# Masked cross-attention followed by a top-two mixture-of-experts layer

A Trainium2 kernel in raw Bass, and a series of changes to it. Each change is traced through the code, then its result is given.

A sweep over 64 tiles of 128 tokens runs layer norm, masked attention against a per-tile context, a second layer norm and router logits, each stage working at its own offset in `range(B + 8)` ticks. Every four tiles the vector engine picks two experts per token and computes a destination row for each, and the gpsimd engine scatters the rows of `xe` to `x1_rows`, grouped by first expert. A table of block starts and expert offsets is then built, and `NQ` = 71 blocks per pass go through the gated expert network, first from `x1_rows` to `z_rows`, then from `z_rows` to the output. Rings such as `x_sb`, `cc_sb`, `bi` and `bo` and two-deep buffers are reused under counting semaphores. No engine is ordered against another, nor a same-engine read after a write, except by these waits.

## The inputs

The reference program's inputs, by name, type and shape:

~~~text
x: float32 [64, 128, 512]
ctx_2048: float32 [64, 128, 512]
mask_BxS2_bk0: bool [64, 128]
L0_ffn_G: float32 [512, 8]
L0_ffn_gate_w: float32 [8, 64, 512]
L0_ffn_up_w: float32 [8, 64, 512]
L0_ffn_down_w: float32 [8, 512, 64]
L0_ffn_lora_A: float32 [8, 16, 512]
L0_ffn_lora_B: float32 [8, 512, 16]
~~~

## The kernel

This version passes the check below.

~~~python
from contextlib import ExitStack
import numpy as np
import concourse.bass as bass
from concourse import mybir
F32 = mybir.dt.float32
BF16 = mybir.dt.bfloat16
I32 = mybir.dt.int32
U32 = mybir.dt.uint32
U8 = mybir.dt.uint8
ALU = mybir.AluOpType
ACT = mybir.ActivationFunctionType
AX = mybir.AxisListType
B, S, D = 64, 128, 512
P = 128
KD = D // P
E, FE, R = 8, 64, 16
TOK = B * S
EPS = 1e-5
BIG = 1e30
SCALE = 1.0 / np.sqrt(float(D))
TB = 4
NB = B // TB
REGION = TOK + 2 * P
NOWHERE = E // 2 * REGION
ROWS = NOWHERE + P
SKIP = 1 << 20
XW, MEAN, RSTD, W1, ROW1, W2, ROW2, TOKEN = 520, 512, 513, 514, 515, 516, 517, 518
ZW, H_AT, META = 1028, D, 2 * D
NMETA = 3
NQ = TOK // P + E - 1
GU = 2 * FE + R
KG = FE + R
WE = KD * GU + D
TICKS = 2 * (NQ + 2)
RX, RC, RE = 9, 4, 16
RI, RO = 4, 6
IDENT, BEFORE, BASE, SIGN, BLOCK0, STEP, IOTA, UPTO, PART, IDS = 0, 128, 256, 264, 272, 280, 288, 296, 360, 361
NCONST = IDS + TB
def xattn_moe(nc, x, cc, mask, wd, g, consts, out):
    with ExitStack() as stack:
        def sb(name, shape, dt=F32):
            return stack.enter_context(nc.sbuf_tensor(name, [P] + shape, dt))
        def sem(name):
            return stack.enter_context(nc.semaphore(name))
        def bank(name):
            return stack.enter_context(nc.psum_tensor(name, [P, 512], F32))
        banks = [bank(f"bank{i}") for i in range(8)]
        xT_ps, sc_ps, pT_ps, h2T_ps = banks[0], banks[1], banks[2], banks[5]
        rd_ps, rt_ps = banks[3:5], banks[6:8]
        hT_ps, gu_ps, gT_ps, y_ps = banks[0:2], banks[2:4], banks[4], banks[5:7]
        wd_sb = sb("wd_sb", [E, WE])
        wd_flat = wd_sb[:].rearrange("p e f -> p (e f)")
        g_sb = sb("g_sb", [KD, E])
        const_sb = sb("const_sb", [NCONST])
        ident = const_sb[:, IDENT:IDENT + P]
        before, ones = sb("before", [P], BF16), sb("ones", [P], BF16)
        nhalf, nhalf4 = sb("nhalf", [1]), sb("nhalf4", [TB])
        pad = sb("pad", [ZW])
        x_sb = sb("x_sb", [RX, D])
        cc_sb = sb("cc_sb", [RC, 2, D])
        mask_sb = sb("mask_sb", [B, S], U8)
        bias, valid, offset = sb("bias", [TB, S]), sb("valid", [B]), sb("offset", [TB])
        st1, mv1, var1, rstd1 = sb("st1", [2, 6]), sb("mv1", [2, TB, 2]), sb("var1", [TB]), sb("rstd1", [2, TB])
        xn, xnT = sb("xn", [2, D]), sb("xnT", [2, KD, P])
        masked, rowmin = sb("masked", [2, S]), sb("rowmin", [2, 1])
        prob, rowsum, rinv = sb("prob", [2, S]), sb("rowsum", [2, 1]), sb("rinv", [2, 1])
        pT = sb("pT", [2, S])
        xe = sb("xe", [RE, XW])
        st2, var2 = sb("st2", [2, 6]), sb("var2", [2, 1])
        h2, h2T = sb("h2", [2, D]), sb("h2T", [2, KD, P])
        top, which = sb("top", [TB, E]), sb("which", [TB, E], U32)
        lexp, lsum, linv = sb("lexp", [TB, E]), sb("lsum", [TB]), sb("linv", [TB])
        hot = sb("hot", [2, TB + 1, 2 * E], BF16)
        place = sb("place", [TB, 2, E])
        counts, blocks = sb("counts", [2, E], I32), sb("blocks", [2, E], I32)
        ends2, ends, past = sb("ends2", [2, E, E]), sb("ends", [2, E]), sb("past", [2, E])
        begins, first_row = sb("begins", [2, E]), sb("first_row", [2, E + 1])
        jump, jumps = sb("jump", [2, E]), sb("jumps", [2])
        expert, table = sb("expert", [2]), sb("table", [4])
        table_i, fill_i = sb("table_i", [4, P], I32), sb("fill_i", [2 * E], I32)
        bi, bo = sb("bi", [RI, ZW]), sb("bo", [RO, ZW])
        hT = sb("hT", [2, KD, P])
        th, t1, gg, ggT = sb("th", [2, FE]), sb("t1", [2, KG]), sb("gg", [2, KG]), sb("ggT", [2, P])
        x1_rows = nc.dram_tensor("x1_rows", (ROWS, XW), F32).ap()
        z_rows = nc.dram_tensor("z_rows", (ROWS, ZW), F32).ap()
        out_rows = out.rearrange("b s d -> (b s) d")
        x_loaded = [sem(f"x_loaded{i}") for i in range(RX)]
        cc_loaded = [sem(f"cc_loaded{i}") for i in range(RC)]
        const_loaded, g_loaded, wd_loaded = map(sem, ("const_loaded", "g_loaded", "wd_loaded"))
        mask_loaded = [sem(f"mask_loaded{i}") for i in range(4)]
        set_up, pad_set, before_ready = sem("set_up"), sem("pad_set"), sem("before_ready")
        st1_done, mv1_ready, rstd1_step, xn_ready = map(sem, ("st1_done", "mv1_ready", "rstd1_step", "xn_ready"))
        xT_done, xnT_ready, scores_done = map(sem, ("xT_done", "xnT_ready", "scores_done"))
        valid_ready, offset_ready, bias_ready = sem("valid_ready"), sem("offset_ready"), sem("bias_ready")
        masked_ready, prob_ready, rinv_ready = map(sem, ("masked_ready", "prob_ready", "rinv_ready"))
        pT_done, pT_ready, readout_done, x1_ready = map(sem, ("pT_done", "pT_ready", "readout_done", "x1_ready"))
        st2_done, mv2_ready, rstd2_step, h2_ready = map(sem, ("st2_done", "mv2_ready", "rstd2_step", "h2_ready"))
        h2T_done, h2T_ready, logits_done = map(sem, ("h2T_done", "h2T_ready", "logits_done"))
        top_ready, which_ready, gap_ready, lexp_ready, hot_ready = map(sem, ("top_ready", "which_ready", "gap_ready", "lexp_ready", "hot_ready"))
        lsum_ready, linv_ready, count_done, place_step, row_ready, seen_ready = map(
            sem, ("lsum_ready", "linv_ready", "count_done", "place_step", "row_ready", "seen_ready"))
        x1_scattered = [sem(f"x1_scattered{i}") for i in range(RE // TB)]
        total_done, tab_step, table_ready, tabT_done, tabT_ready, fill_ready = map(
            sem, ("total_done", "tab_step", "table_ready", "tabT_done", "tabT_ready", "fill_ready"))
        padded1, padded2 = sem("padded1"), sem("padded2")
        block_loaded = [sem(f"block_loaded{i}") for i in range(RI)]
        block_stored = [sem(f"block_stored{i}") for i in range(RO)]
        h_ready, hT_done, hT_ready, gu_done, th_ready, t1_ready, gg_ready, ggT_done, ggT_ready, y_done, meta_ready, z_ready = map(
            sem, ("h_ready", "hT_done", "hT_ready", "gu_done", "th_ready", "t1_ready", "gg_ready", "ggT_done", "ggT_ready",
                  "y_done", "meta_ready", "z_ready"))
        def stored_before(q, s):
            return 16 * len(range(s, q, RO))
        def in_tick(t, stage):
            k, q = divmod(t - stage, NQ + 2)
            return k * NQ + q if 0 <= k < 2 and q < NQ else None
        block = stack.enter_context(nc.Block())
        @block.sync
        def _(sp):
            def load_x(n):
                if n >= RX:
                    sp.wait_ge(x1_ready, n - RX + 1)
                sp.dma_start(x_sb[:, n % RX, :], x[n]).then_inc(x_loaded[n % RX], 16)
            def load_cc(n):
                if n >= RC:
                    sp.wait_ge(readout_done, n - RC + 1)
                sp.dma_start(cc_sb[:, n % RC, :, :], cc[n]).then_inc(cc_loaded[n % RC], 16)
            load_x(0)
            load_x(1)
            load_x(2)
            load_x(3)
            sp.dma_start(const_sb[:], consts).then_inc(const_loaded, 16)
            load_cc(0)
            for m in range(4):
                n = B // 4
                sp.dma_start(mask_sb[:, m * n:(m + 1) * n, :], mask[m * n:(m + 1) * n].partition_broadcast(P)).then_inc(mask_loaded[m], 16)
                if m == 0:
                    load_x(4)
                    load_cc(1)
                    sp.dma_start(g_sb[:], g).then_inc(g_loaded, 16)
            load_x(5)
            load_cc(2)
            load_x(6)
            load_cc(3)
            load_x(7)
            load_x(8)
            for n in range(4, B):
                load_cc(n)
                if n + 5 < B:
                    load_x(n + 5)
                if n % 2 == 0 and n // 2 - 2 < E:
                    e = n // 2 - 2
                    sp.dma_start(wd_sb[:, e, :], wd[:, e, :]).then_inc(wd_loaded, 16)
            def fill(rows, width, k, filled):
                for e in range(E):
                    at = sp.value_load(fill_i[0:1, k * E + e:k * E + e + 1], min_val=0, max_val=NOWHERE - P)
                    sp.dma_start(rows[bass.ds(at, P), :], pad[:, 0:width]).then_inc(filled, 16)
                sp.dma_start(rows[NOWHERE:NOWHERE + P, :], pad[:, 0:width]).then_inc(filled, 16)
            def load_block(q, rows, width):
                k, at = divmod(q, NQ)
                first = sp.value_load(table_i[0:1, 2 + k, at:at + 1], min_val=0, max_val=NOWHERE)
                if q >= RI:
                    sp.wait_ge(z_ready, q - RI + 1)
                sp.dma_start(bi[:, q % RI, 0:width], rows[bass.ds(first, P), :]).then_inc(block_loaded[q % RI], 16)
            sp.wait_ge(pad_set, 2)
            sp.wait_ge(fill_ready, 1)
            fill(x1_rows, XW, 0, padded1)
            sp.wait_ge(tabT_ready, 1)
            for i in range(RE // TB):
                sp.wait_ge(x1_scattered[i], 16 * RE * (B // RE) // (RE // TB))
            sp.wait_ge(padded1, 16 * (E + 1))
            for q in range(NQ):
                load_block(q, x1_rows, XW)
                if q == 3:
                    fill(z_rows, ZW, 1, padded2)
            sp.wait_ge(padded2, 16 * (E + 1))
            for s in range(RO):
                sp.wait_ge(block_stored[s], stored_before(NQ, s))
            for q in range(NQ, 2 * NQ):
                load_block(q, z_rows, ZW)
            for s in range(RO):
                sp.wait_ge(block_stored[s], stored_before(2 * NQ, s))
        @block.tensor
        def _(pe):
            def turn_x(n):
                pe.wait_ge(xn_ready, n + 1)
                if n >= 1:
                    pe.wait_ge(xnT_ready, n)
                for k in range(KD):
                    mm = pe.transpose(xT_ps[:, k * P:(k + 1) * P], xn[:, n % 2, k * P:(k + 1) * P], ident)
                mm.then_inc(xT_done, 1)
            def scores(n):
                pe.wait_ge(xnT_ready, n + 1)
                pe.wait_ge(cc_loaded[n % RC], 16 * (n // RC + 1))
                if n >= 1:
                    pe.wait_ge(masked_ready, n)
                for k in range(KD):
                    mm = pe.matmul(sc_ps[:, 0:S], xnT[:, n % 2, k, :], cc_sb[:, n % RC, 1, k * S:(k + 1) * S], start=(k == 0), stop=(k == KD - 1))
                mm.then_inc(scores_done, 1)
            def turn_prob(n):
                pe.wait_ge(prob_ready, n + 1)
                if n >= 1:
                    pe.wait_ge(pT_ready, n)
                pe.transpose(pT_ps[:, 0:S], prob[:, n % 2, :], ident).then_inc(pT_done, 1)
            def readout(n):
                pe.wait_ge(pT_ready, n + 1)
                if n >= 2:
                    pe.wait_ge(x1_ready, n - 1)
                pe.matmul(rd_ps[n % 2][:], pT[:, n % 2, :], cc_sb[:, n % RC, 0, :], start=True, stop=True).then_inc(readout_done, 1)
            def turn_h2(n):
                pe.wait_ge(h2_ready, n + 1)
                if n >= 1:
                    pe.wait_ge(h2T_ready, n)
                for k in range(KD):
                    mm = pe.transpose(h2T_ps[:, k * P:(k + 1) * P], h2[:, n % 2, k * P:(k + 1) * P], ident)
                mm.then_inc(h2T_done, 1)
            def logits(n):
                m, b = divmod(n, TB)
                pe.wait_ge(h2T_ready, n + 1)
                if n == 0:
                    pe.wait_ge(g_loaded, 16)
                if b == 0 and m >= 2:
                    pe.wait_ge(place_step, 3 * (m - 2) + 1)
                for k in range(KD):
                    mm = pe.matmul(rt_ps[m % 2][:, b * E:(b + 1) * E], h2T[:, n % 2, k, :], g_sb[:, k, :], start=(k == 0), stop=(k == KD - 1))
                mm.then_inc(logits_done, 1)
            def rank(m):
                i, width = m % 2, 2 * E
                counted = rt_ps[i][:, 64:64 + TB * width]
                pe.wait_ge(hot_ready, m + 1)
                pe.wait_ge(seen_ready, m + 1)
                if m == 0:
                    pe.wait_ge(before_ready, 1)
                chosen = hot[:, i, 0:TB, :].rearrange("p b f -> p (b f)")
                pe.matmul(counted, before[:], chosen, start=True, stop=False)
                for back in range(1, TB):
                    pe.matmul(counted[:, back * width:], ones[:], chosen[:, 0:(TB - back) * width], start=False, stop=False)
                pe.matmul(counted, ones[:], hot[:, i, TB:TB + 1, :].broadcast_to([P, TB, width]), start=False, stop=True).then_inc(count_done, 1)
            pe.wait_ge(const_loaded, 16)
            for t in range(B + 8):
                if t < B:
                    turn_x(t)
                if 0 <= t - 4 < B:
                    logits(t - 4)
                if t >= 9 and (t - 9) % TB == 0 and (t - 9) // TB < NB:
                    rank((t - 9) // TB)
                if 0 <= t - 1 < B:
                    turn_prob(t - 1)
                if t < B:
                    scores(t)
                if 0 <= t - 3 < B:
                    turn_h2(t - 3)
                if 0 <= t - 1 < B:
                    readout(t - 1)
            pe.wait_ge(seen_ready, NB + 1)
            pe.matmul(rt_ps[NB % 2][:, 0:2 * E], ones[:], hot[:, NB % 2, TB, :], start=True, stop=True).then_inc(total_done, 1)
            pe.wait_ge(table_ready, 1)
            for k in range(4):
                mm = pe.matmul(rt_ps[1][0:1, k * P:(k + 1) * P], table[:, k:k + 1], ident, start=True, stop=True)
            mm.then_inc(tabT_done, 1)
            def turn_h(q):
                if q < NQ:
                    pe.wait_ge(h_ready, q + 1)
                    h = bo[:, q % RO, H_AT:H_AT + D]
                else:
                    pe.wait_ge(block_loaded[q % RI], 16 * (q // RI + 1))
                    h = bi[:, q % RI, H_AT:H_AT + D]
                if q >= 2:
                    pe.wait_ge(hT_ready, q - 1)
                for k in range(KD):
                    mm = pe.transpose(hT_ps[q % 2][:, k * P:(k + 1) * P], h[:, k * P:(k + 1) * P], ident)
                mm.then_inc(hT_done, 1)
            def expert_at(q):
                k, at = divmod(q, NQ)
                return pe.value_load(table_i[0:1, k, at:at + 1], min_val=0, max_val=(E - 1) * WE)
            def gate_up(q, at):
                pe.wait_ge(hT_ready, q + 1)
                if q >= 2:
                    pe.wait_ge(gg_ready, q - 1)
                for k in range(KD):
                    mm = pe.matmul(gu_ps[q % 2][:, 0:GU], hT[:, q % 2, k, :], wd_flat[:, bass.ds(at + k * GU, GU)], start=(k == 0), stop=(k == KD - 1))
                mm.then_inc(gu_done, 1)
            def turn_gated(q):
                pe.wait_ge(gg_ready, q + 1)
                if q >= 1:
                    pe.wait_ge(ggT_ready, q)
                pe.transpose(gT_ps[0:KG, 0:P], gg[:, q % 2, :], ident).then_inc(ggT_done, 1)
            def down(q, at):
                pe.wait_ge(ggT_ready, q + 1)
                if q >= 2:
                    pe.wait_ge(z_ready, q - 1)
                pe.matmul(y_ps[q % 2][:], ggT[0:KG, q % 2, :], wd_flat[0:KG, bass.ds(at + KD * GU, D)], start=True, stop=True).then_inc(y_done, 1)
            pe.wait_ge(tabT_ready, 1)
            pe.wait_ge(wd_loaded, 16 * E)
            experts = {}
            for t in range(TICKS):
                turn, into, back = in_tick(t, 0), in_tick(t, 1), in_tick(t, 2)
                if turn is not None:
                    experts[turn] = expert_at(turn)
                if back is not None:
                    turn_gated(back)
                if turn is not None:
                    turn_h(turn)
                if into is not None:
                    gate_up(into, experts[into])
                if back is not None:
                    down(back, experts.pop(back))
        @block.scalar
        def _(act):
            def keep_xT(n):
                act.wait_ge(xT_done, n + 1)
                if n >= 2:
                    act.wait_ge(scores_done, n - 1)
                act.copy(xnT[:, n % 2, :, :], xT_ps[:].rearrange("p (k s) -> p k s", k=KD)).then_inc(xnT_ready, 1)
            def keep_pT(n):
                act.wait_ge(pT_done, n + 1)
                if n >= 2:
                    act.wait_ge(readout_done, n - 1)
                act.activation(pT[:, n % 2, :], pT_ps[:, 0:S], ACT.Copy, scale=valid[:, n:n + 1]).then_inc(pT_ready, 1)
            def keep_h2T(n):
                act.wait_ge(h2T_done, n + 1)
                if n >= 2:
                    act.wait_ge(logits_done, n - 1)
                act.copy(h2T[:, n % 2, :, :], h2T_ps[:].rearrange("p (k s) -> p k s", k=KD)).then_inc(h2T_ready, 1)
            def mask_bias(m):
                act.wait_ge(offset_ready, m + 1)
                if m >= 1:
                    act.wait_ge(masked_ready, TB * m)
                for b in range(TB):
                    copy = act.activation(bias[:, b, :], mask_sb[:, TB * m + b, :], ACT.Identity, scale=BIG, bias=offset[:, b:b + 1])
                copy.then_inc(bias_ready, 1)
            def softmax_exp(n):
                act.wait_ge(masked_ready, n + 1)
                if n >= 2:
                    act.wait_ge(pT_done, n - 1)
                    act.wait_ge(rinv_ready, n - 1)
                act.activation(prob[:, n % 2, :], masked[:, n % 2, :], ACT.Exp, scale=-1.0, bias=rowmin[:, n % 2, :],
                               accum_out=rowsum[:, n % 2, :]).then_inc(prob_ready, 1)
            def router_exp(m):
                act.wait_ge(gap_ready, m + 1)
                act.activation(lexp[:], lexp[:], ACT.Exp).then_inc(lexp_ready, 1)
            act.wait_ge(const_loaded, 16)
            act.copy(before[:], const_sb[:, BEFORE:BEFORE + P]).then_inc(before_ready, 1)
            for t in range(B + 8):
                if t < B and t % TB == 0:
                    mask_bias(t // TB)
                if t < B:
                    keep_xT(t)
                if 0 <= t - 1 < B:
                    keep_pT(t - 1)
                if 0 <= t - 3 < B:
                    keep_h2T(t - 3)
                if t < B:
                    softmax_exp(t)
                if t >= 8 and (t - 8) % TB == 0 and (t - 8) // TB < NB:
                    router_exp((t - 8) // TB)
            act.wait_ge(tabT_done, 1)
            act.copy(table_i[0:1, :, :], rt_ps[1][0:1, :].rearrange("p (k q) -> p k q", k=4)).then_inc(tabT_ready, 1)
            def keep_hT(q):
                act.wait_ge(hT_done, q + 1)
                if q >= 2:
                    act.wait_ge(gu_done, q - 1)
                act.copy(hT[:, q % 2, :, :], hT_ps[q % 2][:].rearrange("p (k s) -> p k s", k=KD)).then_inc(hT_ready, 1)
            def half_tanh(q):
                act.wait_ge(gu_done, q + 1)
                if q >= 2:
                    act.wait_ge(t1_ready, q - 1)
                act.activation(th[:, q % 2, :], gu_ps[q % 2][:, 0:FE], ACT.Tanh, scale=0.5).then_inc(th_ready, 1)
            def keep_gated(q):
                act.wait_ge(ggT_done, q + 1)
                if q >= 2:
                    act.wait_ge(y_done, q - 1)
                act.copy(ggT[0:KG, q % 2, :], gT_ps[0:KG, 0:P]).then_inc(ggT_ready, 1)
            for t in range(TICKS):
                turn, into, back = in_tick(t, 0), in_tick(t, 1), in_tick(t, 2)
                if back is not None:
                    keep_gated(back)
                if turn is not None:
                    keep_hT(turn)
                if into is not None:
                    half_tanh(into)
        @block.vector
        def _(dve):
            def stats_x(n):
                m, b = divmod(n, TB)
                dve.wait_ge(x_loaded[n % RX], 16 * (n // RX + 1))
                if n >= 2:
                    dve.wait_ge(mv1_ready, n - 1)
                dve.bn_stats(st1[:, n % 2, :], x_sb[:, n % RX, :]).then_inc(st1_done, 1)
                if m >= 2:
                    dve.wait_ge(xn_ready, n - 2 * TB + 1)
                dve.wait_ge(st1_done, n + 1)
                dve.bn_aggr(mv1[:, m % 2, b, :], st1[:, n % 2, :]).then_inc(mv1_ready, 1)
            def any_valid(m):
                tiles = slice(TB * m, TB * m + TB)
                if m % (NB // 4) == 0:
                    dve.wait_ge(mask_loaded[m // (NB // 4)], 16)
                dve.tensor_reduce(valid[:, tiles], mask_sb[:, tiles, :], AX.X, ALU.max).then_inc(valid_ready, 1)
                dve.wait_ge(valid_ready, m + 1)
                if m >= 1:
                    dve.wait_ge(bias_ready, m)
                dve.tensor_scalar(offset[:], valid[:, tiles], -BIG, None, ALU.mult).then_inc(offset_ready, 1)
            def normalise_x(n):
                m, b = divmod(n, TB)
                dve.wait_ge(rstd1_step, 2 * m + 2)
                if n >= 2:
                    dve.wait_ge(xT_done, n - 1)
                dve.tensor_scalar(xn[:, n % 2, :], x_sb[:, n % RX, :], mv1[:, m % 2, b, 0:1], rstd1[:, m % 2, b:b + 1],
                                  ALU.subtract, ALU.mult).then_inc(xn_ready, 1)
            def mask_scores(n):
                dve.wait_ge(scores_done, n + 1)
                dve.wait_ge(bias_ready, n // TB + 1)
                if n >= 2:
                    dve.wait_ge(prob_ready, n - 1)
                dve.tensor_tensor_reduce(masked[:, n % 2, :], sc_ps[:, 0:S], bias[:, n % TB, :], -SCALE, 3e38, ALU.add, ALU.min,
                                         rowmin[:, n % 2, :]).then_inc(masked_ready, 1)
            def row_weights(n):
                dve.wait_ge(prob_ready, n + 1)
                if n >= 2:
                    dve.wait_ge(x1_ready, n - 1)
                dve.reciprocal(rinv[:, n % 2, :], rowsum[:, n % 2, :]).then_inc(rinv_ready, 1)
            def add_readout(n):
                m, b = divmod(n, TB)
                dve.wait_ge(rinv_ready, n + 1)
                dve.wait_ge(readout_done, n + 1)
                if n >= RE and b == 0:
                    slots = RE // TB
                    dve.wait_ge(x1_scattered[m % slots], 16 * TB * (m // slots))
                dve.scalar_tensor_tensor(out=xe[:, n % RE, 0:D], in0=rd_ps[n % 2][:], scalar=rinv[:, n % 2, :], in1=x_sb[:, n % RX, :],
                                         op0=ALU.mult, op1=ALU.add).then_inc(x1_ready, 1)
            def stats_x1(n):
                dve.wait_ge(x1_ready, n + 1)
                if n >= 2:
                    dve.wait_ge(mv2_ready, n - 1)
                dve.bn_stats(st2[:, n % 2, :], xe[:, n % RE, 0:D]).then_inc(st2_done, 1)
                dve.wait_ge(st2_done, n + 1)
                dve.bn_aggr(xe[:, n % RE, MEAN:RSTD + 1], st2[:, n % 2, :]).then_inc(mv2_ready, 1)
            def normalise_x1(n):
                dve.wait_ge(rstd2_step, 2 * n + 2)
                if n >= 2:
                    dve.wait_ge(h2T_done, n - 1)
                dve.tensor_scalar(h2[:, n % 2, :], xe[:, n % RE, 0:D], xe[:, n % RE, MEAN:MEAN + 1], xe[:, n % RE, RSTD:RSTD + 1],
                                  ALU.subtract, ALU.mult).then_inc(h2_ready, 1)
            def slots_of(m):
                at = TB * m % RE
                return slice(at, at + TB)
            def pick(m):
                ps = rt_ps[m % 2]
                dve.wait_ge(logits_done, TB * m + TB)
                if m >= 1:
                    dve.wait_ge(lexp_ready, m)
                for b in range(TB):
                    op = dve.max(top[:, b, :], ps[:, b * E:(b + 1) * E])
                op.then_inc(top_ready, 1)
                dve.wait_ge(top_ready, m + 1)
                if m >= 1:
                    dve.wait_ge(hot_ready, m)
                for b in range(TB):
                    op = dve.max_index(which[:, b, :], top[:, b, :], ps[:, b * E:(b + 1) * E])
                op.then_inc(which_ready, 1)
            def choose(m):
                dve.wait_ge(which_ready, m + 1)
                dve.tensor_tensor(hot[:, m % 2, 0:TB, :].rearrange("p b (k e) -> p b k e", k=2),
                                  which[:, :, 0:2].rearrange("p b (k o) -> p b k o", o=1).broadcast_to([P, TB, 2, E]),
                                  const_sb[:, IOTA:IOTA + E].rearrange("p (b k e) -> p b k e", b=1, k=1).broadcast_to([P, TB, 2, E]),
                                  ALU.is_equal).then_inc(hot_ready, 1)
                dve.tensor_tensor(lexp[:], top[:], top[:, :, 0:1].broadcast_to([P, TB, E]), ALU.subtract).then_inc(gap_ready, 1)
            def seen(m):
                dve.wait_ge(hot_ready, m + 1)
                with nc.allow_low_precision(reason="counts of at most B tokens are exact in bf16"):
                    dve.tensor_reduce(hot[:, 1 - m % 2, TB, :], hot[:, m % 2, :, :].rearrange("p b f -> p f b"), AX.X, ALU.add).then_inc(seen_ready, 1)
            def weigh(m):
                dve.wait_ge(lexp_ready, m + 1)
                dve.tensor_reduce(lsum[:], lexp[:], AX.X, ALU.add).then_inc(lsum_ready, 1)
                dve.wait_ge(lsum_ready, m + 1)
                dve.reciprocal(linv[:], lsum[:]).then_inc(linv_ready, 1)
                dve.wait_ge(linv_ready, m + 1)
                dve.scalar_tensor_tensor(out=xe[:, slots_of(m), W1:W2 + 1:2], in0=lexp[:, :, 0:2], scalar=0.5,
                                         in1=linv[:].rearrange("p (b o) -> p b o", o=1).broadcast_to([P, TB, 2]),
                                         op0=ALU.mult, op1=ALU.mult)
            def locate(m):
                ps = rt_ps[m % 2][:, 64:64 + 2 * E * TB].rearrange("p (b k e) -> p (b k) e", b=TB, k=2)
                base = const_sb[:, BASE:BASE + E].rearrange("p (b e) -> p b e", b=1).broadcast_to([P, 2 * TB, E])
                sign = const_sb[:, SIGN:SIGN + E].rearrange("p (b e) -> p b e", b=1).broadcast_to([P, 2 * TB, E])
                spots = place[:].rearrange("p b k e -> p (b k) e")
                dve.wait_ge(count_done, m + 1)
                if m >= 1:
                    dve.wait_ge(row_ready, m)
                dve.tensor_tensor(spots, ps, sign, ALU.mult).then_inc(place_step, 1)
                dve.wait_ge(place_step, 3 * m + 1)
                dve.tensor_tensor(spots, spots, base, ALU.add).then_inc(place_step, 1)
                dve.wait_ge(place_step, 3 * m + 2)
                dve.tensor_tensor(place[:], place[:], hot[:, m % 2, 0:TB, :].rearrange("p b (k e) -> p b k e", k=2), ALU.mult).then_inc(place_step, 1)
                dve.tensor_scalar(xe[:, slots_of(m), TOKEN].bitcast(I32), const_sb[:, IDS:IDS + TB], float(TB * P * m), None, ALU.add)
                dve.wait_ge(place_step, 3 * m + 3)
                with nc.allow_low_precision(reason="one row number and zeros, exact in float32"):
                    dve.tensor_reduce(xe[:, slots_of(m), ROW1:ROW2 + 1:2].bitcast(I32), place[:], AX.X, ALU.add).then_inc(row_ready, 1)
            dve.memset(hot[:, 0, TB, :], 0.0).then_inc(seen_ready, 1)
            for n in range(4):
                stats_x(n)
            dve.wait_ge(const_loaded, 16)
            any_valid(0)
            normalise_x(0)
            for t in range(B + 8):
                if t + 4 < B:
                    stats_x(t + 4)
                if t + 1 < B:
                    normalise_x(t + 1)
                if 0 <= t - 2 < B:
                    normalise_x1(t - 2)
                m, part = divmod(t - 8, TB)
                if m >= 0:
                    if part == 0:
                        pick(m)
                        choose(m)
                        seen(m)
                    if part == 1:
                        weigh(m)
                        locate(m)
                if t % TB == 2 and t // TB + 1 < NB:
                    any_valid(t // TB + 1)
                if t < B:
                    mask_scores(t)
                if 0 <= t - 1 < B:
                    row_weights(t - 1)
                    add_readout(t - 1)
                    stats_x1(t - 1)
            def of_expert(at):
                return const_sb[:, at:at + E].rearrange("p (k e) -> p k e", k=1).broadcast_to([P, 2, E])
            total = rt_ps[NB % 2][:, 0:2 * E].rearrange("p (k e) -> p k e", k=2)
            upto = const_sb[:, UPTO:UPTO + E * E].rearrange("p (k e f) -> p k e f", k=1, e=E).broadcast_to([P, 2, E, E])
            q_here = const_sb[:, PART:PART + 1]
            dve.memset(first_row[:, :, E], float(NOWHERE))
            dve.wait_ge(total_done, 1)
            dve.tensor_scalar(counts[:], total, float(P - 1), None, ALU.add).then_inc(tab_step, 1)
            dve.tensor_tensor(begins[:], total, of_expert(SIGN), ALU.mult).then_inc(tab_step, 1)
            dve.wait_ge(tab_step, 1)
            dve.tensor_scalar(blocks[:], counts[:], 7, None, ALU.logical_shift_right).then_inc(tab_step, 1)
            dve.wait_ge(tab_step, 2)
            dve.tensor_tensor(fill_i[:].rearrange("p (k e) -> p k e", k=2), begins[:], of_expert(BLOCK0), ALU.add).then_inc(fill_ready, 1)
            dve.wait_ge(tab_step, 3)
            dve.tensor_tensor(ends2[:], blocks[:].rearrange("p k (o e) -> p k o e", o=1).broadcast_to([P, 2, E, E]), upto, ALU.mult).then_inc(tab_step, 1)
            dve.wait_ge(tab_step, 4)
            dve.tensor_reduce(ends[:], ends2[:], AX.X, ALU.add).then_inc(tab_step, 1)
            dve.wait_ge(tab_step, 5)
            dve.wait_ge(fill_ready, 1)
            dve.tensor_tensor(begins[:], ends[:], blocks[:], ALU.subtract).then_inc(tab_step, 1)
            dve.tensor_scalar(past[:], ends[:], q_here, None, ALU.is_le).then_inc(tab_step, 1)
            dve.wait_ge(tab_step, 6)
            dve.scalar_tensor_tensor(out=begins[:], in0=begins[:], scalar=q_here, in1=of_expert(STEP), op0=ALU.subtract, op1=ALU.mult).then_inc(tab_step, 1)
            dve.wait_ge(tab_step, 7)
            dve.tensor_reduce(expert[:], past[:], AX.X, ALU.add).then_inc(tab_step, 1)
            dve.wait_ge(tab_step, 8)
            dve.tensor_tensor(first_row[:, :, 0:E], begins[:], of_expert(BLOCK0), ALU.add).then_inc(tab_step, 1)
            dve.wait_ge(tab_step, 9)
            dve.tensor_scalar(table[:, 0:2], expert[:], float(E - 1), float(WE), ALU.min, ALU.mult).then_inc(tab_step, 1)
            dve.wait_ge(tab_step, 10)
            dve.tensor_tensor(jump[:], first_row[:, :, 1:], first_row[:, :, 0:E], ALU.subtract).then_inc(tab_step, 1)
            dve.wait_ge(tab_step, 12)
            dve.tensor_tensor(jump[:], jump[:], past[:], ALU.mult).then_inc(tab_step, 1)
            dve.wait_ge(tab_step, 13)
            dve.tensor_reduce(jumps[:], jump[:], AX.X, ALU.add).then_inc(tab_step, 1)
            dve.wait_ge(tab_step, 14)
            dve.tensor_tensor(table[:, 2:4], jumps[:], first_row[:, :, 0], ALU.add).then_inc(table_ready, 1)
            def normalise(q):
                i, o = q % RI, q % RO
                dve.wait_ge(block_loaded[i], 16 * (q // RI + 1))
                if q >= RO:
                    dve.wait_ge(block_stored[o], stored_before(q, o))
                dve.tensor_scalar(bo[:, o, H_AT:H_AT + D], bi[:, i, 0:D], bi[:, i, MEAN:MEAN + 1], bi[:, i, RSTD:RSTD + 1],
                                  ALU.subtract, ALU.mult).then_inc(h_ready, 1)
            def gated(q):
                j = q % 2
                dve.wait_ge(th_ready, q + 1)
                if q >= 2:
                    dve.wait_ge(gg_ready, q - 1)
                dve.scalar_tensor_tensor(out=t1[:, j, 0:FE], in0=th[:, j, :], scalar=1.0, in1=gu_ps[j][:, 0:FE],
                                         op0=ALU.add, op1=ALU.mult).then_inc(t1_ready, 1)
                dve.wait_ge(t1_ready, q + 1)
                if q >= 2:
                    dve.wait_ge(ggT_done, q - 1)
                dve.tensor_tensor(gg[:, j, :], t1[:, j, :], gu_ps[j][:, FE:GU], ALU.mult).then_inc(gg_ready, 1)
            def add_expert(q):
                i, o = q % RI, q % RO
                meta, w = (W2, W1) if q < NQ else (META, META)
                if q >= NQ:
                    dve.wait_ge(block_stored[o], stored_before(q, o))
                dve.tensor_copy(bo[:, o, META:META + NMETA].bitcast(I32), bi[:, i, meta:meta + NMETA].bitcast(I32)).then_inc(meta_ready, 1)
                dve.wait_ge(y_done, q + 1)
                dve.scalar_tensor_tensor(out=bo[:, o, 0:D], in0=y_ps[q % 2][:], scalar=bi[:, i, w:w + 1], in1=bi[:, i, 0:D],
                                         op0=ALU.mult, op1=ALU.add).then_inc(z_ready, 1)
            dve.memset(t1[:, :, FE:KG], 2.0)
            normalise(0)
            for t in range(TICKS):
                into, back = in_tick(t, 1), in_tick(t, 2)
                if t + 1 < NQ:
                    normalise(t + 1)
                if into is not None:
                    gated(into)
                if back is not None:
                    add_expert(back)
        @block.gpsimd
        def _(pool):
            def rstd_x(m):
                pool.wait_ge(mv1_ready, TB * m + TB)
                if m >= 1:
                    pool.wait_ge(rstd1_step, 2 * m)
                pool.tensor_scalar(var1[:], mv1[:, m % 2, :, 1], EPS, None, ALU.add).then_inc(rstd1_step, 1)
                pool.wait_ge(rstd1_step, 2 * m + 1)
                if m >= 2:
                    pool.wait_ge(xn_ready, TB * (m - 1))
                pool.tensor_tensor(rstd1[:, m % 2, :], var1[:], nhalf4[:], ALU.pow).then_inc(rstd1_step, 1)
            def rstd_x1(n):
                at = xe[:, n % RE, RSTD:RSTD + 1]
                pool.wait_ge(mv2_ready, n + 1)
                if n >= 2:
                    pool.wait_ge(rstd2_step, 2 * (n - 1))
                pool.tensor_scalar(var2[:, n % 2, :], at, EPS, None, ALU.add).then_inc(rstd2_step, 1)
                pool.wait_ge(rstd2_step, 2 * n + 1)
                pool.tensor_tensor(at, var2[:, n % 2, :], nhalf[:], ALU.pow).then_inc(rstd2_step, 1)
            def scatter_x1(n):
                m = n // TB
                pool.wait_ge(row_ready, m + 1)
                pool.indirect_dma_start(
                    out=x1_rows[:, :], out_offset=bass.IndirectOffsetOnAxis(ap=xe[:, n % RE, ROW1:ROW1 + 1].bitcast(I32), axis=0),
                    in_=xe[:, n % RE, :], in_offset=None, bounds_check=ROWS - 1, oob_is_err=False).then_inc(x1_scattered[m % (RE // TB)], 16)
            def scatter_block(q, rows, nrows, width, at):
                o = q % RO
                pool.wait_ge(z_ready, q + 1)
                pool.wait_ge(meta_ready, q + 1)
                pool.indirect_dma_start(
                    out=rows, out_offset=bass.IndirectOffsetOnAxis(ap=bo[:, o, META + at:META + at + 1].bitcast(I32), axis=0),
                    in_=bo[:, o, 0:width], in_offset=None, bounds_check=nrows - 1, oob_is_err=False).then_inc(block_stored[o], 16)
            pool.memset(nhalf[:], -0.5)
            pool.memset(nhalf4[:], -0.5).then_inc(set_up, 1)
            pool.memset(xe[:, :, TOKEN + 1:XW], 0.0)
            pool.memset(bo[:, :, META + NMETA:ZW], 0.0)
            pool.memset(ones[:], 1.0).then_inc(set_up, 1)
            pool.memset(pad[:], 0.0).then_inc(pad_set, 1)
            pool.wait_ge(set_up, 2)
            rstd_x(0)
            pool.wait_ge(pad_set, 1)
            pool.memset(pad[:, ROW2:ROW2 + 1].bitcast(I32), SKIP)
            pool.memset(pad[:, META + 1:META + 3].bitcast(I32), SKIP).then_inc(pad_set, 1)
            for t in range(B + 8):
                if t % TB == 3 and t // TB + 1 < NB:
                    rstd_x(t // TB + 1)
                if 0 <= t - 1 < B:
                    rstd_x1(t - 1)
                if 0 <= t - 10:
                    scatter_x1(t - 10)
            for n in range(B - 2, B):
                scatter_x1(n)
            for q in range(2 * NQ):
                if q < NQ:
                    scatter_block(q, z_rows[:, :], ROWS, ZW, 1)
                else:
                    scatter_block(q, out_rows, TOK, D, 2)
def kernel(x, ctx_2048, mask_BxS2_bk0, L0_ffn_G, L0_ffn_gate_w, L0_ffn_up_w, L0_ffn_down_w, L0_ffn_lora_A, L0_ffn_lora_B):
    import concourse.bacc as bacc
    from concourse.bass_utils import run_bass_kernel_spmd
    x, ctx = np.asarray(x), np.asarray(ctx_2048)
    mask = np.asarray(mask_BxS2_bk0)
    by_feature = ctx.transpose(0, 2, 1).reshape(B, KD, P, S).transpose(0, 2, 1, 3).reshape(B, P, D)
    cc = np.concatenate([ctx, by_feature], 2).reshape(B, P, 2, D)
    into = np.concatenate([np.asarray(w) for w in (L0_ffn_gate_w, L0_ffn_up_w, L0_ffn_lora_A)], 1)
    into = into.transpose(2, 0, 1).reshape(KD, P, E, GU).transpose(1, 2, 0, 3).reshape(P, E, KD * GU)
    back = np.concatenate([np.asarray(w).transpose(2, 0, 1) for w in (L0_ffn_down_w, L0_ffn_lora_B)], 0)
    wd = np.concatenate([into, np.concatenate([back, np.zeros((P - KG, E, D), np.float32)], 0)], 2)
    g = np.asarray(L0_ffn_G).reshape(KD, P, E).transpose(1, 0, 2)
    consts = np.zeros((P, NCONST), np.float32)
    consts[:, IDENT:IDENT + P] = np.eye(P)
    consts[:, BEFORE:BEFORE + P] = np.triu(np.ones((P, P)), 1)
    low, odd = np.arange(E) // 2 * REGION, np.arange(E) % 2
    consts[:, BASE:BASE + E] = low + odd * (REGION - 1)
    consts[:, SIGN:SIGN + E] = 1 - 2 * odd
    consts[:, BLOCK0:BLOCK0 + E] = low + odd * (REGION - P)
    consts[:, STEP:STEP + E] = P * (2 * odd - 1)
    consts[:, IOTA:IOTA + E] = np.arange(E)
    consts[:, UPTO:UPTO + E * E] = np.tril(np.ones((E, E))).reshape(-1)
    consts[:, PART] = np.arange(P)
    consts[:, IDS:IDS + TB] = np.arange(P)[:, None] + P * np.arange(TB)
    arrays = {"x": x, "cc": cc, "mask": mask, "wd": wd, "g": g, "consts": consts}
    arrays = {f"in_{n}": np.ascontiguousarray(a) for n, a in arrays.items()}
    nc = bacc.Bacc("TRN2", target_bir_lowering=False, num_devices=1)
    args = [nc.dram_tensor(n, a.shape, mybir.dt.from_np(a.dtype), kind="ExternalInput").ap() for n, a in arrays.items()]
    args.append(nc.dram_tensor("out_x", (B, S, D), F32, kind="ExternalOutput").ap())
    xattn_moe(nc, *args)
    return run_bass_kernel_spmd(nc, [arrays], core_ids=[0]).results[0]["out_x"]
~~~

## The check

Each version is built for the chip and then run in the instruction-level simulator with its race detector on. The run must end, and the outputs must be finite and agree with the reference within bounds. A version can fail by a data race (a PSUM bank conflict among them), a semaphore race, a deadlock, NaN or inf, wrong values, a read of memory that it has not written, or a refusal by the build. The simulator fills memory that was never written with NaN and refuses most reads of bytes that still belong to an earlier tile.

## Change 1, to the kernel above

~~~diff
--- before.py
+++ after.py
@@ -26,14 +26,15 @@
 SKIP = 1 << 20
 XW, MEAN, RSTD, W1, ROW1, W2, ROW2, TOKEN = 520, 512, 513, 514, 515, 516, 517, 518
 ZW, H_AT, META = 1028, D, 2 * D
-NMETA = 3
+NMETA = 4
 NQ = TOK // P + E - 1
 GU = 2 * FE + R
 KG = FE + R
 WE = KD * GU + D
+SWEEP = B + 11
 TICKS = 2 * (NQ + 2)
-RX, RC, RE = 9, 4, 16
-RI, RO = 4, 6
+RX, RC, RE = 11, 5, 16
+RI, RO = 8, 8
 IDENT, BEFORE, BASE, SIGN, BLOCK0, STEP, IOTA, UPTO, PART, IDS = 0, 128, 256, 264, 272, 280, 288, 296, 360, 361
 NCONST = IDS + TB
 def xattn_moe(nc, x, cc, mask, wd, g, consts, out):
~~~

The change deepens the rings `RX`, `RC`, `RI` and `RO`, raises `NMETA` to 4 and defines a constant `SWEEP`. Two things are to be checked: whether all tensors, with the larger `x_sb`, `cc_sb`, `bi` and `bo`, fit in the SBUF available per partition, and whether the range `META + NMETA:ZW` of `bo` is one that `pool.memset` accepts.

All `sb` tensors share one partition's bytes. The Trainium skill, "SBUF — State Buffer", gives about 208 KiB usable on trn2, which is 212,992 bytes. Ahead of `bi` stand `wd_sb` with 8 * 1088 * 4 = 34,816 bytes, `xe` with 33,280, `x_sb` now 11 * 512 * 4 = 22,528, `cc_sb` now 5 * 2 * 512 * 4 = 20,480, `mask_sb` 8,192, `xn`, `xnT`, `h2` and `h2T` together 16,384, `pad` 4,112, and the smaller tensors 11,856. The sum is 151,648.

`bi` with eight slots adds 8 * 1028 * 4 = 32,896 and brings it to 184,544. At most 28,448 bytes remain. `bo` with eight slots needs another 32,896, and `hT`, `th`, `t1`, `gg` and `ggT` follow it with 6,912 more. The allocation of `bo` does not fit.

`META + NMETA` is 1024 + 4 = 1028, equal to `ZW`, so `bo[:, :, META + NMETA:ZW]` holds no column. The allocations precede every engine block, so the build ends at `bo` before it reaches that `pool.memset`.

Verdict: the build refuses it.

Result: the version was refused by the build.

~~~text
AssertionError: ran out of SBUF while allocating tensor bo (dt.float32[128, 8, 1028]); need 32896B, have 27936B (base=201408, top=229344)
  line 688, in kernel: xattn_moe(nc, *args)
  line 82, in xattn_moe: bi, bo = sb("bi", [RI, ZW]), sb("bo", [RO, ZW])
  line 43, in sb: return stack.enter_context(nc.sbuf_tensor(name, [P] + shape, dt))
~~~

## Change 2, to the kernel above

~~~diff
--- before.py
+++ after.py
@@ -31,7 +31,6 @@
 GU = 2 * FE + R
 KG = FE + R
 WE = KD * GU + D
-TICKS = 2 * (NQ + 2)
 RX, RC, RE = 9, 4, 16
 RI, RO = 4, 6
 IDENT, BEFORE, BASE, SIGN, BLOCK0, STEP, IOTA, UPTO, PART, IDS = 0, 128, 256, 264, 272, 280, 288, 296, 360, 361
@@ -110,9 +109,6 @@
                   "y_done", "meta_ready", "z_ready"))
         def stored_before(q, s):
             return 16 * len(range(s, q, RO))
-        def in_tick(t, stage):
-            k, q = divmod(t - stage, NQ + 2)
-            return k * NQ + q if 0 <= k < 2 and q < NQ else None
         block = stack.enter_context(nc.Block())
         @block.sync
         def _(sp):
@@ -251,6 +247,7 @@
                     turn_h2(t - 3)
                 if 0 <= t - 1 < B:
                     readout(t - 1)
+            rank(NB - 1)
             pe.wait_ge(seen_ready, NB + 1)
             pe.matmul(rt_ps[NB % 2][:, 0:2 * E], ones[:], hot[:, NB % 2, TB, :], start=True, stop=True).then_inc(total_done, 1)
             pe.wait_ge(table_ready, 1)
@@ -292,18 +289,17 @@
             pe.wait_ge(tabT_ready, 1)
             pe.wait_ge(wd_loaded, 16 * E)
             experts = {}
-            for t in range(TICKS):
-                turn, into, back = in_tick(t, 0), in_tick(t, 1), in_tick(t, 2)
-                if turn is not None:
-                    experts[turn] = expert_at(turn)
-                if back is not None:
-                    turn_gated(back)
-                if turn is not None:
-                    turn_h(turn)
-                if into is not None:
-                    gate_up(into, experts[into])
-                if back is not None:
-                    down(back, experts.pop(back))
+            for t in range(2 * NQ + 2):
+                if t < 2 * NQ:
+                    experts[t] = expert_at(t)
+                if 0 <= t - 2:
+                    turn_gated(t - 2)
+                if t < 2 * NQ:
+                    turn_h(t)
+                if 0 <= t - 1 < 2 * NQ:
+                    gate_up(t - 1, experts[t - 1])
+                if 0 <= t - 2:
+                    down(t - 2, experts.pop(t - 2))
         @block.scalar
         def _(act):
             def keep_xT(n):
@@ -353,6 +349,7 @@
                     softmax_exp(t)
                 if t >= 8 and (t - 8) % TB == 0 and (t - 8) // TB < NB:
                     router_exp((t - 8) // TB)
+            router_exp(NB - 1)
             act.wait_ge(tabT_done, 1)
             act.copy(table_i[0:1, :, :], rt_ps[1][0:1, :].rearrange("p (k q) -> p k q", k=4)).then_inc(tabT_ready, 1)
             def keep_hT(q):
@@ -370,14 +367,13 @@
                 if q >= 2:
                     act.wait_ge(y_done, q - 1)
                 act.copy(ggT[0:KG, q % 2, :], gT_ps[0:KG, 0:P]).then_inc(ggT_ready, 1)
-            for t in range(TICKS):
-                turn, into, back = in_tick(t, 0), in_tick(t, 1), in_tick(t, 2)
-                if back is not None:
-                    keep_gated(back)
-                if turn is not None:
-                    keep_hT(turn)
-                if into is not None:
-                    half_tanh(into)
+            for t in range(2 * NQ + 2):
+                if 0 <= t - 2:
+                    keep_gated(t - 2)
+                if t < 2 * NQ:
+                    keep_hT(t)
+                if 0 <= t - 1 < 2 * NQ:
+                    half_tanh(t - 1)
         @block.vector
         def _(dve):
             def stats_x(n):
@@ -524,6 +520,11 @@
                     row_weights(t - 1)
                     add_readout(t - 1)
                     stats_x1(t - 1)
+            pick(NB - 1)
+            choose(NB - 1)
+            seen(NB - 1)
+            weigh(NB - 1)
+            locate(NB - 1)
             def of_expert(at):
                 return const_sb[:, at:at + E].rearrange("p (k e) -> p k e", k=1).broadcast_to([P, 2, E])
             total = rt_ps[NB % 2][:, 0:2 * E].rearrange("p (k e) -> p k e", k=2)
@@ -590,14 +591,13 @@
                                          op0=ALU.mult, op1=ALU.add).then_inc(z_ready, 1)
             dve.memset(t1[:, :, FE:KG], 2.0)
             normalise(0)
-            for t in range(TICKS):
-                into, back = in_tick(t, 1), in_tick(t, 2)
+            for t in range(2 * NQ + 2):
                 if t + 1 < NQ:
                     normalise(t + 1)
-                if into is not None:
-                    gated(into)
-                if back is not None:
-                    add_expert(back)
+                if 0 <= t - 1 < 2 * NQ:
+                    gated(t - 1)
+                if 0 <= t - 2:
+                    add_expert(t - 2)
         @block.gpsimd
         def _(pool):
             def rstd_x(m):
~~~

The change runs both expert passes as one continuous pipeline and adds calls of `rank`, `router_exp`, `pick`, `choose`, `seen`, `weigh` and `locate` for batch `NB - 1` after the sweep loops. Two things are to be checked: whether the added calls' accesses to `lexp`, `hot` and `rt_ps` are ordered across engines, and whether `turn_h(NQ)` waits only on work issued before it.

In the scalar engine's loop nothing follows `router_exp(15)` at `t == 68`, so the added `router_exp(15)` stands directly behind it. Its only wait is `gap_ready` for 16, the count that released the first call. It reads `lexp`, which the first call writes in place, and no wait on `lexp_ready` lies between. Back-to-back ACTIVATEs overlap by about 93 ns, so queue order does not finish the write first. That is a data race on `lexp`.

The added `rank(15)` rewrites `rt_ps[1]` while `locate(15)` reads it on `count_done` 16, and the added `seen(15)` rewrites `hot[:, 0, TB, :]` under the total matmul. `locate(15)` and the added vector calls stand behind `weigh(15)`, which waits for the first exponential to complete. The second exponential has no such wait, so its read is met first.

`turn_h(71)` waits `block_loaded[3]` for 288. `load_block(71)` stands behind the store of block 69, whose `down(69)` follows `turn_h(71)` on its queue. That is a deadlock, but the expert loop starts only after `tabT_ready`.

Verdict: it fails with a data race.

Result: the version failed with a data race.

~~~text
RaceCondition: Single-core race (core 0)
READ(lexp) without proper synchronization with prior op WRITE(lexp) which is Activation instruction #337, but this READ is only synchronized with Activation instructions through #336.
Prior Instruction I-13498 : ACT Activation wait:S[gap_ready]>=16 out=[dt.float32@lexp_set:[[32, 128], [1, 32]]] in=[dt.float32@lexp_set:[[32, 128], [1, 32]], 0, 1, 0] func=ActivationFunctionType.Exp  update:S[lexp_ready]++1
Current Instruction I-13500 : ACT Activation wait:S[gap_ready]>=16 out=[dt.float32@lexp_set:[[32, 128], [1, 32]]] in=[dt.float32@lexp_set:[[32, 128], [1, 32]], 0, 1, 0] func=ActivationFunctionType.Exp  update:S[lexp_ready]++1
~~~

## Change 3, to the kernel above

~~~diff
--- before.py
+++ after.py
@@ -31,7 +31,6 @@
 GU = 2 * FE + R
 KG = FE + R
 WE = KD * GU + D
-TICKS = 2 * (NQ + 2)
 RX, RC, RE = 9, 4, 16
 RI, RO = 4, 6
 IDENT, BEFORE, BASE, SIGN, BLOCK0, STEP, IOTA, UPTO, PART, IDS = 0, 128, 256, 264, 272, 280, 288, 296, 360, 361
@@ -110,9 +109,6 @@
                   "y_done", "meta_ready", "z_ready"))
         def stored_before(q, s):
             return 16 * len(range(s, q, RO))
-        def in_tick(t, stage):
-            k, q = divmod(t - stage, NQ + 2)
-            return k * NQ + q if 0 <= k < 2 and q < NQ else None
         block = stack.enter_context(nc.Block())
         @block.sync
         def _(sp):
@@ -251,6 +247,7 @@
                     turn_h2(t - 3)
                 if 0 <= t - 1 < B:
                     readout(t - 1)
+            rank(NB - 1)
             pe.wait_ge(seen_ready, NB + 1)
             pe.matmul(rt_ps[NB % 2][:, 0:2 * E], ones[:], hot[:, NB % 2, TB, :], start=True, stop=True).then_inc(total_done, 1)
             pe.wait_ge(table_ready, 1)
@@ -292,18 +289,17 @@
             pe.wait_ge(tabT_ready, 1)
             pe.wait_ge(wd_loaded, 16 * E)
             experts = {}
-            for t in range(TICKS):
-                turn, into, back = in_tick(t, 0), in_tick(t, 1), in_tick(t, 2)
-                if turn is not None:
-                    experts[turn] = expert_at(turn)
-                if back is not None:
-                    turn_gated(back)
-                if turn is not None:
-                    turn_h(turn)
-                if into is not None:
-                    gate_up(into, experts[into])
-                if back is not None:
-                    down(back, experts.pop(back))
+            for t in range(2 * NQ + 2):
+                if t < 2 * NQ:
+                    experts[t] = expert_at(t)
+                if 0 <= t - 2:
+                    turn_gated(t - 2)
+                if t < 2 * NQ:
+                    turn_h(t)
+                if 0 <= t - 1 < 2 * NQ:
+                    gate_up(t - 1, experts[t - 1])
+                if 0 <= t - 2:
+                    down(t - 2, experts.pop(t - 2))
         @block.scalar
         def _(act):
             def keep_xT(n):
@@ -353,6 +349,7 @@
                     softmax_exp(t)
                 if t >= 8 and (t - 8) % TB == 0 and (t - 8) // TB < NB:
                     router_exp((t - 8) // TB)
+            router_exp(NB - 1)
             act.wait_ge(tabT_done, 1)
             act.copy(table_i[0:1, :, :], rt_ps[1][0:1, :].rearrange("p (k q) -> p k q", k=4)).then_inc(tabT_ready, 1)
             def keep_hT(q):
@@ -370,14 +367,13 @@
                 if q >= 2:
                     act.wait_ge(y_done, q - 1)
                 act.copy(ggT[0:KG, q % 2, :], gT_ps[0:KG, 0:P]).then_inc(ggT_ready, 1)
-            for t in range(TICKS):
-                turn, into, back = in_tick(t, 0), in_tick(t, 1), in_tick(t, 2)
-                if back is not None:
-                    keep_gated(back)
-                if turn is not None:
-                    keep_hT(turn)
-                if into is not None:
-                    half_tanh(into)
+            for t in range(2 * NQ + 2):
+                if 0 <= t - 2:
+                    keep_gated(t - 2)
+                if t < 2 * NQ:
+                    keep_hT(t)
+                if 0 <= t - 1 < 2 * NQ:
+                    half_tanh(t - 1)
         @block.vector
         def _(dve):
             def stats_x(n):
@@ -524,6 +520,11 @@
                     row_weights(t - 1)
                     add_readout(t - 1)
                     stats_x1(t - 1)
+            pick(NB - 1)
+            choose(NB - 1)
+            seen(NB - 1)
+            weigh(NB - 1)
+            locate(NB - 1)
             def of_expert(at):
                 return const_sb[:, at:at + E].rearrange("p (k e) -> p k e", k=1).broadcast_to([P, 2, E])
             total = rt_ps[NB % 2][:, 0:2 * E].rearrange("p (k e) -> p k e", k=2)
@@ -590,14 +591,13 @@
                                          op0=ALU.mult, op1=ALU.add).then_inc(z_ready, 1)
             dve.memset(t1[:, :, FE:KG], 2.0)
             normalise(0)
-            for t in range(TICKS):
-                into, back = in_tick(t, 1), in_tick(t, 2)
+            for t in range(2 * NQ + 2):
                 if t + 1 < NQ:
                     normalise(t + 1)
-                if into is not None:
-                    gated(into)
-                if back is not None:
-                    add_expert(back)
+                if 0 <= t - 1 < 2 * NQ:
+                    gated(t - 1)
+                if 0 <= t - 2:
+                    add_expert(t - 2)
         @block.gpsimd
         def _(pool):
             def rstd_x(m):
@@ -632,8 +632,6 @@
                     in_=bo[:, o, 0:width], in_offset=None, bounds_check=nrows - 1, oob_is_err=False).then_inc(block_stored[o], 16)
             pool.memset(nhalf[:], -0.5)
             pool.memset(nhalf4[:], -0.5).then_inc(set_up, 1)
-            pool.memset(xe[:, :, TOKEN + 1:XW], 0.0)
-            pool.memset(bo[:, :, META + NMETA:ZW], 0.0)
             pool.memset(ones[:], 1.0).then_inc(set_up, 1)
             pool.memset(pad[:], 0.0).then_inc(pad_set, 1)
             pool.wait_ge(set_up, 2)
~~~

The change makes the expert passes one continuous pipeline, adds post-loop calls of the routing steps for batch `NB - 1`, and removes the memsets of the last columns of `xe` and `bo`. Two things are to be checked: whether `turn_h(NQ)` waits only on work issued before it, and whether every column that `scatter_x1` and `scatter_block` send has been written.

`turn_h(71)` waits `block_loaded[3]` for 16 * 18 = 288, and the first pass supplies 17 loads, 272. `load_block(71)` stands behind a wait on `block_stored[3]` for 192, which includes block 69, and `down(69)` follows `turn_h(71)` in tick 71. The expert loops hold a deadlock, and the added `router_exp(15)` rereads `lexp` with no wait on the first call. Both lie at or beyond the end of the sweep.

`scatter_x1(n)` sends `xe[:, n % RE, :]`, all `XW` = 520 columns. `add_readout` writes columns 0 to 511, `bn_aggr` 512 and 513, `weigh` 514 and 516, `locate` 515, 517 and 518. Column 519 belonged to the removed `pool.memset(xe[:, :, TOKEN + 1:XW], 0.0)`.

`scatter_x1(0)` issues at tick 10 once `row_ready` is 1, early in the sweep, and reads the unwritten column 519. The expert passes use columns 0 to 518 only, so on a chip this read alone would do no harm; the check refuses it. Column 1027 of `bo` is unwritten too, but `scatter_block` comes later.

Verdict: it reads memory that it has not written, or goes out of bounds.

Result: the version read memory that it had not written, or went out of bounds.

~~~text
RuntimeError: Attempt to read data for sbuf tensor xe (id: 32) accessed memory that's partially uninitialized
~~~

## Change 4, to the kernel above

~~~diff
--- before.py
+++ after.py
@@ -590,14 +590,15 @@
                                          op0=ALU.mult, op1=ALU.add).then_inc(z_ready, 1)
             dve.memset(t1[:, :, FE:KG], 2.0)
             normalise(0)
+            normalise(1)
             for t in range(TICKS):
                 into, back = in_tick(t, 1), in_tick(t, 2)
-                if t + 1 < NQ:
-                    normalise(t + 1)
                 if into is not None:
                     gated(into)
                 if back is not None:
                     add_expert(back)
+                if t + 2 < NQ:
+                    normalise(t + 2)
         @block.gpsimd
         def _(pool):
             def rstd_x(m):
~~~

The change calls `normalise(1)` before the vector engine's expert loop and, in each tick, calls `normalise(t + 2)` after `add_expert` instead of `normalise(t + 1)` before `gated`. Two things are to be checked: whether the `block_loaded` wait in `normalise(t + 2)` needs no `z_ready` increment issued after it, and whether the `bo` slot it writes has been stored by its previous user.

`load_block(q)` waits `z_ready` for `q - 3`, raised by `add_expert(q - 4)`; blocks 0 to 3 need none. In tick `t` the vector engine issues `gated(t - 1)`, `add_expert(t - 2)`, then `normalise(t + 2)`. With `q = t + 2` the increment wanted is that of `add_expert(t - 2)`, issued just before: `normalise(4)` in tick 2 needs `add_expert(0)`. That call waits for `down(t - 2)`, which follows `turn_h(t)` on the tensor queue, and `normalise(t)` was issued in tick `t - 2` or before the loop. No wait points forward.

`normalise(q)` writes slot `q % RO` of six and waits `block_stored[o]` for `stored_before(q, o)`, whose last store is `scatter_block(q - 6)`; for `q` = 6 this is 16. That scatter needs `z_ready` and `meta_ready` at `q - 5`, from `add_expert(q - 6)` in tick `q - 4`, while `normalise(q)` stands in tick `q - 2`. The full 16 means the old slot has been sent. `t + 2 < NQ` ends with `normalise(70)` in tick 68, so all 71 blocks are covered once.

Verdict: it passes the check.

Result: the version passed the check.
